# Top-k masked token fusion followed by residual self-attention over image tokens

A Trainium2 kernel in raw Bass, and a series of changes to it. Each change is traced through the code, then its result is given.

The kernel loads 16 images of 128 channels by 256 tokens into `tok` as eight pairs, each with its own semaphore `x_in[i]`, and computes density logits on TensorE and a top-25 mask on VectorE. `fuse(i)` multiplies the combined projection by a pair of `tok`, using `float32r` high and low parts of both, `fused_out(i)` adds the bias `c_col` on ScalarE, and `token_step(i)` copies the fused values into `tok` where the broadcast mask is set. Query and key projections are split into three bfloat16 parts, written to `parts_dram` and read back as `q_stack` and `k_stack` for the score matmuls. Attention then runs per image with alternating buffers: scores, row maximum, shifted transposed scores, exponential, weighted values, normalisation, transpose and residual addition. Each engine has its own queue, and explicit semaphores with counted waits order the queues against each other.

## The inputs

The reference program's inputs, by name, type and shape:

~~~text
x: float32 [16, 128, 16, 16]
L0_conv_text_emb: float32 [192]
L0_conv_density_w: float32 [128]
L0_conv_density_b: float32 []
L0_conv_sparse_w: float32 [64, 128]
L0_conv_sparse_b: float32 [64]
L0_conv_text_w: float32 [64, 192]
L0_conv_text_b: float32 [64]
L0_conv_out_w: float32 [128, 64]
L0_conv_out_b: float32 [128]
L1_conv_Wq: float32 [16, 128]
L1_conv_bq: float32 [16]
L1_conv_Wk: float32 [16, 128]
L1_conv_bk: float32 [16]
L1_conv_Wv: float32 [128, 128]
L1_conv_bv: float32 [128]
L1_conv_gamma: float32 [1]
~~~

## The kernel

This version passes the check below.

~~~python
from contextlib import ExitStack
import concourse.bass as bass
from concourse import mybir
from concourse.alu_op_type import AluOpType as ALU
ACT = mybir.ActivationFunctionType
AX = mybir.AxisListType
F32 = mybir.dt.float32
F32R = mybir.dt.float32r
BF16 = mybir.dt.bfloat16
U32 = mybir.dt.uint32
TOPK = 25
SIGMOID_IS_ONE = 16.635532
SIGMOID_IS_ZERO = -88.72284
TAKEN = -3.0e38
QUERY_PARTS = [0, 1, 2, 0, 1, 0]
KEY_PARTS = [0, 0, 0, 1, 1, 2]
STACK_RUNS = [(0, 3, 0, 0), (3, 2, 0, 1), (5, 1, 0, 2)]
def parameter_columns(C, E, T, D):
    widths = [("density_w", 1), ("density_b", 1), ("gamma", 1), ("bv", 1), ("out_b", 1), ("bqk", 1),
              ("wvT", C), ("wqkT", 2 * D), ("outwT", C), ("sparse_w", C), ("sparse_b", 1), ("text_b", 1),
              ("text_wT", 2 * E), ("emb", 2)]
    at, columns = 0, {}
    for name, width in widths:
        columns[name] = slice(at, at + width)
        at += width
    return columns, at
def sparse_fusion_attention(nc, x, params, E, T, D, out):
    B, C, H, W = x.shape
    HW = H * W
    QUAD = 32
    GB = 128 // QUAD
    G = B // GB
    PB = 2
    NP = B // PB
    JC = HW // 128
    NS = len(QUERY_PARTS)
    K = NS * D
    STACK_LOADS = [[0], [1], [2, 3]]
    HB = B // 2
    VC = C + 1
    assert C == 128 and 2 * D == QUAD and B == G * GB
    COLS, PAR_COLS = parameter_columns(C, E, T, D)
    PAR_EARLY = COLS["outwT"].start
    parts_dram = nc.dram_tensor("parts_dram", (3, 2, D, B, HW), BF16, kind="Internal").ap()
    part_write = parts_dram.rearrange("t s d b n -> t b (s d) n")
    part_read = parts_dram.rearrange("t s d b n -> s t d (b n)")
    x_view = x.rearrange("b c h w -> c b (h w)")
    out_view = out.rearrange("b c h w -> c b (h w)")
    with ExitStack() as ctx:
        def sb(name, shape, dt=F32):
            return ctx.enter_context(nc.sbuf_tensor(name, shape, dt))
        def sem(name):
            return ctx.enter_context(nc.semaphore(name))
        bank = [ctx.enter_context(nc.psum_tensor(f"bank{i}", [128, 512], F32)) for i in range(8)]
        def block_of(name, rows):
            return par[0:rows, COLS[name]]
        tok = sb("tok", [128, B, HW])
        fused = sb("fused", [128, B, HW])
        x_high = sb("x_high", [128, B, HW], F32R)
        x_low = sb("x_low", [128, B, HW], F32R)
        par = sb("par", [128, PAR_COLS])
        density_w_col, density_b_col = block_of("density_w", C), block_of("density_b", 128)
        gamma_col, bv_col, out_b_col = block_of("gamma", C), block_of("bv", C), block_of("out_b", C)
        bqk_col = block_of("bqk", 128)
        wvT_raw, wqkT, outwT = block_of("wvT", C), block_of("wqkT", C), block_of("outwT", E)
        sparse_rows = block_of("sparse_w", E)
        sparse_b_col, text_b_col = block_of("sparse_b", E), block_of("text_b", E)
        text_wT, emb_cols = block_of("text_wT", T // 2), block_of("emb", T // 2)
        wvT = sb("wvT", [C, C])
        gbv = sb("gbv", [C, 1])
        fuseT_high = sb("fuseT_high", [C, C], F32R)
        fuseT_low = sb("fuseT_low", [C, C], F32R)
        e_sum = sb("e_sum", [E, 1])
        c_col = sb("c_col", [C, 1])
        dens_w = sb("dens_w", [C, 2, QUAD])
        ident = sb("ident", [128, 128])
        key_a = sb("key_a", [128, 2, HW])
        key_b = sb("key_b", [128, 2, HW])
        top8 = sb("top8", [128, 8])
        last8 = sb("last8", [128, 8])
        mask = sb("mask", [128, 2, HW], BF16)
        sel = sb("sel", [128, HB, 128], BF16)
        rem1 = sb("rem1", [128, 2, HW])
        parts = sb("parts", [128, G, 3, HW], BF16)
        q_stack = sb("q_stack", [K, B, HW], BF16)
        k_stack = sb("k_stack", [K, B, HW], BF16)
        val = sb("val", [128, B, JC, VC])
        ones = sb("ones", [128, 128], BF16)
        neg_max = sb("neg_max", [128, 2, JC])
        shift = sb("shift", [128, 2, JC, 128], BF16)
        ew = sb("ew", [128, 2, JC, HW])
        rsum = sb("rsum", [128, 2, JC])
        att = sb("att", [128, 2, JC, C])
        x_in = [sem(f"x_in{i}") for i in range(NP)]
        high_ready = sem("high_ready")
        low_ready_dve = sem("low_ready_dve")
        low_ready_pool = sem("low_ready_pool")
        fuse_high_ready = sem("fuse_high_ready")
        par_in = [sem("par_in0"), sem("par_in1")]
        dens_w_zero = sem("dens_w_zero")
        dens_w_ready = sem("dens_w_ready")
        ident_zero = sem("ident_zero")
        ident_ready = sem("ident_ready")
        sel_zero = sem("sel_zero")
        const_ready = sem("const_ready")
        wvT_ready = sem("wvT_ready")
        fuse_done = sem("fuse_done")
        fuse_ready = sem("fuse_ready")
        text_done = sem("text_done")
        text_ready = sem("text_ready")
        c_done = sem("c_done")
        c_ready = sem("c_ready")
        logits_done = sem("logits_done")
        keys_ready = sem("keys_ready")
        topk_step = sem("topk_step")
        mask_ready = sem("mask_ready")
        fused_done = sem("fused_done")
        fused_ready = sem("fused_ready")
        bcast_done = sem("bcast_done")
        tok_ready = sem("tok_ready")
        qk_done = sem("qk_done")
        qk_ready = sem("qk_ready")
        p0_ready = sem("p0_ready")
        r1_ready = sem("r1_ready")
        p1_ready = sem("p1_ready")
        p2_ready = sem("p2_ready")
        parts_out = [sem(f"parts_out{n}") for n in range(len(STACK_LOADS))]
        stack_in = [sem(f"stack_in{n}") for n in range(len(STACK_LOADS))]
        val_done = sem("val_done")
        val_ready = sem("val_ready")
        s_done = sem("s_done")
        max_ready = sem("max_ready")
        shift_ready = sem("shift_ready")
        st_done = sem("st_done")
        ew_ready = sem("ew_ready")
        att_done = sem("att_done")
        rsum_ready = sem("rsum_ready")
        att_ready = sem("att_ready")
        back_done = sem("back_done")
        res_ready = sem("res_ready")
        stored = sem("stored")
        LOW_DVE = 3
        block = ctx.enter_context(nc.Block())
        @block.sync
        def _(sp):
            sp.dma_start(par[:, 0:PAR_EARLY], params[:, 0:PAR_EARLY]).then_inc(par_in[0], 16)
            for i in range(NP):
                sp.dma_start(tok[:, PB * i:PB * (i + 1), :],
                             x_view[:, PB * i:PB * (i + 1), :]).then_inc(x_in[i], 16)
                if i == 0:
                    sp.dma_start(par[:, PAR_EARLY:], params[:, PAR_EARLY:]).then_inc(par_in[1], 16)
            for n, groups in enumerate(STACK_LOADS):
                for t, ready in enumerate((p0_ready, p1_ready, p2_ready)):
                    for g in groups:
                        sp.wait_ge(ready, g + 1)
                        sp.dma_start(part_write[t, GB * g:GB * (g + 1)], parts[:, g, t, :]
                                     ).then_inc(parts_out[n], 16)
                sp.wait_ge(parts_out[n], 16 * 3 * len(groups))
                lo, hi = GB * groups[0], GB * (groups[-1] + 1)
                for first, blocks, q, k in STACK_RUNS:
                    rows = slice(D * first, D * (first + blocks))
                    sp.dma_start(q_stack[rows, lo:hi, :], part_read[0, q:q + blocks, :, HW * lo:HW * hi]
                                 ).then_inc(stack_in[n], 16)
                    sp.dma_start(k_stack[rows, lo:hi, :],
                                 part_read[1, k:k + 1, :, HW * lo:HW * hi].to_broadcast(
                                     [blocks, D, HW * (hi - lo)])).then_inc(stack_in[n], 16)
            with sp.Fori(0, B) as b:
                sp.wait_ge(res_ready, b + 1)
                sp.dma_start(out_view[:, b, :], tok[:, b, :]).then_inc(stored, 16)
            sp.wait_ge(stored, 16 * B)
        @block.gpsimd
        def _(pool):
            pool.memset(sel[:], 0.0).then_inc(sel_zero, 1)
            pool.wait_ge(sel_zero, 1)
            sel_view = sel[:].rearrange("p (g j) n -> p g j n", j=GB)
            pool.affine_select(out=sel_view, in_=sel_view, compare_op=ALU.not_equal, fill=1.0, base=0,
                               pattern=[[-1, 2], [-QUAD, GB], [0, 128]], channel_multiplier=1)
            pool.memset(ones[:], 1.0)
            pool.memset(val[:, :, :, C:VC], 1.0).then_inc(const_ready, 1)
            pool.memset(ident[:], 0.0).then_inc(ident_zero, 1)
            pool.wait_ge(ident_zero, 1)
            pool.affine_select(out=ident[:], in_=ident[:], compare_op=ALU.not_equal, fill=1.0, base=0,
                               pattern=[[-1, 128]], channel_multiplier=1).then_inc(ident_ready, 1)
            for i in range(LOW_DVE, NP):
                pair = slice(PB * i, PB * (i + 1))
                pool.wait_ge(high_ready, i + 1)
                pool.tensor_tensor(x_low[:, pair, :], tok[:, pair, :], x_high[:, pair, :].bitcast(F32),
                                   ALU.subtract).then_inc(low_ready_pool, 1)
            for g in range(G):
                pool.wait_ge(p1_ready, g + 1)
                pool.tensor_tensor(parts[:, g, 2, :], rem1[:, g % 2, :], parts[:, g, 1, :], ALU.subtract
                                   ).then_inc(p2_ready, 1)
            def shift_step(b, s, reused):
                pool.wait_ge(max_ready, b + 1)
                if reused:
                    pool.wait_ge(st_done, b - 1)
                pool.tensor_tensor(shift[:, s], ident[:].unsqueeze(1).to_broadcast([128, JC, 128]),
                                   neg_max[:, s, :].unsqueeze(2).to_broadcast([128, JC, 128]),
                                   ALU.mult).then_inc(shift_ready, 1)
            pool.wait_ge(ident_ready, 1)
            shift_step(0, 0, False)
            shift_step(1, 1, False)
            with pool.Fori(1, B // 2) as i:
                shift_step(2 * i, 0, True)
                shift_step(2 * i + 1, 1, True)
        @block.scalar
        def _(act):
            def high(i):
                act.wait_ge(x_in[i], 16)
                act.copy(x_high[:, PB * i:PB * (i + 1), :], tok[:, PB * i:PB * (i + 1), :]
                         ).then_inc(high_ready, 1)
            for i in range(NP // 2):
                high(i)
            act.wait_ge(par_in[0], 16)
            act.wait_ge(c_done, 1)
            act.activation(c_col[:], bank[7][:, 0:1], ACT.Identity, bias=out_b_col).then_inc(c_ready, 1)
            act.wait_ge(c_ready, 1)
            def fused_out(i):
                act.wait_ge(fused_done, i + 1)
                act.activation(fused[:, PB * i:PB * (i + 1), :],
                               bank[1 + i % 2][:].rearrange("p (b n) -> p b n", b=PB),
                               ACT.Identity, bias=c_col[:]).then_inc(fused_ready, 1)
            def first_part(g):
                act.wait_ge(qk_done, g + 1)
                act.activation(parts[:, g, 0, :], bank[5 + g % 2][:, 0:HW], ACT.Identity, bias=bqk_col
                               ).then_inc(p0_ready, 1)
            def second_part(g):
                act.wait_ge(r1_ready, g + 1)
                act.copy(parts[:, g, 1, :], rem1[:, g % 2, :]).then_inc(p1_ready, 1)
            def val_out(i):
                act.wait_ge(val_done, i + 1)
                act.copy(val[:, PB * i:PB * (i + 1), :, 0:C],
                         bank[7 * (1 - i % 2)][:].rearrange("p (b j n) -> p b j n", b=PB, j=JC)
                         ).then_inc(val_ready, 1)
            for i in range(NP // 2):
                fused_out(i)
                high(NP // 2 + i)
            fused_out(4)
            fused_out(5)
            first_part(0)
            fused_out(6)
            first_part(1)
            second_part(0)
            second_part(1)
            fused_out(7)
            act.wait_ge(const_ready, 1)
            for i in range(NP // 2):
                val_out(i)
            first_part(2)
            first_part(3)
            second_part(2)
            second_part(3)
            def exp_step(b, s, reused):
                act.wait_ge(st_done, b + 1)
                if reused:
                    act.wait_ge(att_done, b - 1)
                act.activation(ew[:, s], bank[3 + s][:].rearrange("p (j n) -> p j n", j=JC), ACT.Exp
                               ).then_inc(ew_ready, 1)
            val_out(4)
            val_out(5)
            exp_step(0, 0, False)
            val_out(6)
            exp_step(1, 1, False)
            val_out(7)
            with act.Fori(1, B // 2) as i:
                exp_step(2 * i, 0, True)
                exp_step(2 * i + 1, 1, True)
        @block.vector
        def _(dve):
            steps = [0]
            def chain(ins):
                steps[0] += 1
                ins.then_inc(topk_step, 1)
                dve.wait_ge(topk_step, steps[0])
            dve.memset(dens_w[:], 0.0).then_inc(dens_w_zero, 1)
            dve.memset(last8[:], TAKEN)
            dve.wait_ge(dens_w_zero, 1)
            dve.wait_ge(par_in[0], 16)
            for g in range(2):
                last = dve.tensor_copy(dens_w[:, g, g:g + 1], density_w_col)
            last.then_inc(dens_w_ready, 1)
            dve.tensor_scalar(wvT[:], wvT_raw, gamma_col, None, ALU.mult)
            dve.tensor_tensor(gbv[:], bv_col, gamma_col, ALU.mult).then_inc(wvT_ready, 1)
            dve.wait_ge(par_in[1], 16)
            dve.wait_ge(text_done, 1)
            dve.tensor_scalar(e_sum[:], bank[7][0:E, 0:1], sparse_b_col, text_b_col, ALU.add, ALU.add
                              ).then_inc(text_ready, 1)
            dve.wait_ge(fuse_done, 1)
            dve.tensor_copy(fuseT_high[:], bank[6][:, 0:C]).then_inc(fuse_high_ready, 1)
            dve.wait_ge(fuse_high_ready, 1)
            dve.tensor_tensor(fuseT_low[:], bank[6][:, 0:C], fuseT_high[:].bitcast(F32), ALU.subtract
                              ).then_inc(fuse_ready, 1)
            for i in range(LOW_DVE):
                pair = slice(PB * i, PB * (i + 1))
                dve.wait_ge(high_ready, i + 1)
                dve.tensor_tensor(x_low[:, pair, :], tok[:, pair, :], x_high[:, pair, :].bitcast(F32),
                                  ALU.subtract).then_inc(low_ready_dve, 1)
            def keys_out(h):
                dve.wait_ge(logits_done, h + 1)
                chain(dve.tensor_scalar(key_b[:, h], bank[5 * h][:, 0:HW], density_b_col, SIGMOID_IS_ONE,
                                        ALU.add, ALU.min))
                dve.tensor_scalar(key_a[:, h], key_b[:, h], SIGMOID_IS_ZERO, None, ALU.max
                                  ).then_inc(keys_ready, 1)
                dve.wait_ge(keys_ready, h + 1)
            def top_k(h):
                keys, free = key_a[:, h], key_b[:, h]
                for _ in range(TOPK // 8):
                    chain(dve.max(top8[:], keys))
                    chain(dve.match_replace(out=free, in_to_replace=top8[:], in_values=keys,
                                            imm_value=TAKEN))
                    keys, free = free, keys
                chain(dve.max(top8[:], keys))
                chain(dve.tensor_copy(last8[:, 0:TOPK % 8], top8[:, 0:TOPK % 8]))
                chain(dve.match_replace(out=free, in_to_replace=last8[:], in_values=keys,
                                        imm_value=TAKEN))
                dve.tensor_scalar(mask[:, h], free, TAKEN, None, ALU.is_equal).then_inc(mask_ready, 1)
            def token_step(i):
                pair = slice(PB * i, PB * (i + 1))
                dve.wait_ge(fused_ready, i + 1)
                dve.wait_ge(bcast_done, i + 1)
                dve.copy_predicated(tok[:, pair, :],
                                    bank[3 + i % 2][:].rearrange("p (b n) -> p b n", b=PB).bitcast(U32),
                                    fused[:, pair, :]).then_inc(tok_ready, 1)
            def remainder(g):
                dve.wait_ge(p0_ready, g + 1)
                if g >= 2:
                    dve.wait_ge(p2_ready, g - 1)
                dve.scalar_tensor_tensor(out=rem1[:, g % 2, :], in0=bank[5 + g % 2][:, 0:HW],
                                         scalar=bqk_col, in1=parts[:, g, 0, :],
                                         op0=ALU.add, op1=ALU.subtract).then_inc(r1_ready, 1)
            keys_out(0)
            top_k(0)
            token_step(0)
            token_step(1)
            keys_out(1)
            token_step(2)
            token_step(3)
            remainder(0)
            remainder(1)
            top_k(1)
            for i in range(NP // 2, NP):
                token_step(i)
            remainder(2)
            remainder(3)
            def max_step(b, s):
                dve.wait_ge(s_done, b + 1)
                dve.tensor_reduce(neg_max[:, s, :], bank[1 + s][:].rearrange("p (c n) -> p c n", c=JC),
                                  axis=AX.X, op=ALU.max, negate=True).then_inc(max_ready, 1)
            def norm_step(b, s):
                o = bank[5 + s][:].rearrange("p (c n) -> p c n", c=JC)
                dve.wait_ge(att_done, b + 1)
                dve.reciprocal(rsum[:, s, :], o[:, :, C]).then_inc(rsum_ready, 1)
                dve.wait_ge(rsum_ready, b + 1)
                dve.tensor_tensor(att[:, s], o[:, :, 0:C],
                                  rsum[:, s, :].unsqueeze(2).to_broadcast([128, JC, C]),
                                  ALU.mult).then_inc(att_ready, 1)
            def result_step(b, s):
                dve.wait_ge(back_done, b + 1)
                dve.scalar_tensor_tensor(out=tok[:, b, :], in0=bank[7 * (1 - s)][:, 0:HW],
                                         scalar=gbv[:], in1=tok[:, b, :],
                                         op0=ALU.add, op1=ALU.add).then_inc(res_ready, 1)
            dve.wait_ge(wvT_ready, 1)
            for b in range(4):
                max_step(b, b % 2)
            norm_step(0, 0)
            max_step(4, 0)
            norm_step(1, 1)
            result_step(0, 0)
            with dve.Fori(1, B // 2 - 2) as i:
                for s in range(2):
                    max_step(2 * i + s + 3, 1 - s)
                    norm_step(2 * i + s, s)
                    result_step(2 * i + s - 1, 1 - s)
            for b in range(B - 4, B):
                if b + 3 < B:
                    max_step(b + 3, (b + 3) % 2)
                norm_step(b, b % 2)
                result_step(b - 1, (b - 1) % 2)
            result_step(B - 1, (B - 1) % 2)
        @block.tensor
        def _(pe):
            def density(g):
                for j in range(GB):
                    if j % PB == 0:
                        pe.wait_ge(x_in[(GB * g + j) // PB], 16)
                    last = pe.matmul(bank[5 * (g // 2)][QUAD * j:QUAD * (j + 1), 0:HW],
                                     dens_w[:, g % 2, :], tok[:, GB * g + j, :],
                                     start=g % 2 == 0, stop=g % 2 == 1)
                if g % 2 == 1:
                    last.then_inc(logits_done, 1)
            def fuse(i):
                if i >= 2:
                    pe.wait_ge(fused_ready, i - 1)
                pe.wait_ge(high_ready, i + 1)
                if i < LOW_DVE:
                    pe.wait_ge(low_ready_dve, i + 1)
                else:
                    pe.wait_ge(low_ready_pool, i - LOW_DVE + 1)
                for n, (f, v) in enumerate(((fuseT_high, x_high), (fuseT_low, x_high), (fuseT_high, x_low))):
                    last = pe.matmul(bank[1 + i % 2][:], f[:],
                                     v[:, PB * i:PB * (i + 1), :].rearrange("p b n -> p (b n)"),
                                     start=n == 0, stop=n == 2)
                last.then_inc(fused_done, 1)
            pe.wait_ge(dens_w_ready, 1)
            density(0)
            pe.wait_ge(par_in[1], 16)
            for t in range(2):
                last = pe.matmul(bank[7][0:E, 0:1], text_wT[:, E * t:E * (t + 1)], emb_cols[:, t:t + 1],
                                 start=t == 0, stop=t == 1)
            last.then_inc(text_done, 1)
            pe.matmul(bank[6][:, 0:C], sparse_rows, outwT, start=True, stop=True).then_inc(fuse_done, 1)
            density(1)
            pe.wait_ge(text_ready, 1)
            pe.matmul(bank[7][:, 0:1], outwT, e_sum[:], start=True, stop=True).then_inc(c_done, 1)
            pe.wait_ge(fuse_ready, 1)
            fuse(0)
            density(2)
            fuse(1)
            density(3)
            fuse(2)
            fuse(3)
            fuse(4)
            fuse(5)
            def broadcast(i):
                if i >= 2:
                    pe.wait_ge(tok_ready, i - 1)
                for b in range(PB * i, PB * (i + 1)):
                    last = pe.matmul(bank[3 + i % 2][:, HW * (b % PB):HW * (b % PB + 1)],
                                     sel[:, b % HB, :], mask[:, b // HB], start=True, stop=True)
                last.then_inc(bcast_done, 1)
            def project(g):
                if g == 0:
                    pe.wait_ge(keys_ready, 2)
                if g >= 2:
                    pe.wait_ge(r1_ready, g - 1)
                for j in range(GB):
                    if j % PB == 0:
                        pe.wait_ge(tok_ready, (GB * g + j) // PB + 1)
                    last = pe.matmul(bank[5 + g % 2][QUAD * j:QUAD * (j + 1), 0:HW], wqkT,
                                     tok[:, GB * g + j, :], start=True, stop=True)
                last.then_inc(qk_done, 1)
            def values(i):
                if i == 0:
                    pe.wait_ge(c_ready, 1)
                    pe.wait_ge(wvT_ready, 1)
                if i >= 2:
                    pe.wait_ge(val_ready, i - 1)
                for c in range(PB * JC):
                    last = pe.matmul(bank[7 * (1 - i % 2)][:, 128 * c:128 * (c + 1)],
                                     tok[:, PB * i + c // JC, 128 * (c % JC):128 * (c % JC + 1)],
                                     wvT[:], start=True, stop=True)
                last.then_inc(val_done, 1)
            pe.wait_ge(const_ready, 1)
            pe.wait_ge(mask_ready, 1)
            broadcast(0)
            broadcast(1)
            broadcast(2)
            broadcast(3)
            project(0)
            fuse(6)
            project(1)
            fuse(7)
            for i in range(NP // 2):
                values(i)
            pe.wait_ge(mask_ready, 2)
            for i in range(NP // 2, NP):
                broadcast(i)
            project(2)
            project(3)
            def scores(b, s):
                for c in range(JC):
                    last = pe.matmul(bank[1 + s][:, HW * c:HW * (c + 1)],
                                     q_stack[:, b, 128 * c:128 * (c + 1)], k_stack[:, b, :],
                                     start=True, stop=True)
                last.then_inc(s_done, 1)
            def scores_transposed(b, s, reused):
                pe.wait_ge(shift_ready, b + 1)
                if reused:
                    pe.wait_ge(ew_ready, b - 1)
                sh = shift[:, s].rearrange("p c n -> p (c n)")
                pe.matmul(bank[3 + s][:], ones[:], sh.unsqueeze(1).to_broadcast([128, JC, HW]),
                          start=True, stop=False)
                for c in range(JC):
                    last = pe.matmul(bank[3 + s][:, HW * c:HW * (c + 1)],
                                     k_stack[:, b, 128 * c:128 * (c + 1)], q_stack[:, b, :],
                                     start=False, stop=c == JC - 1)
                last.then_inc(st_done, 1)
            def attend(b, s, reused):
                pe.wait_ge(ew_ready, b + 1)
                if reused:
                    pe.wait_ge(att_ready, b - 1)
                for c in range(JC):
                    for j in range(JC):
                        last = pe.matmul(bank[5 + s][:, HW * c:HW * c + VC],
                                         ew[:, s, j, 128 * c:128 * (c + 1)], val[:, b, j, :],
                                         start=j == 0, stop=j == JC - 1)
                last.then_inc(att_done, 1)
            def back(b, s, reused):
                pe.wait_ge(att_ready, b + 1)
                if reused:
                    pe.wait_ge(res_ready, b - 1)
                for c in range(JC):
                    last = pe.transpose(bank[7 * (1 - s)][:, 128 * c:128 * (c + 1)], att[:, s, c, :],
                                        ident[:])
                last.then_inc(back_done, 1)
            def step(b, s):
                scores_transposed(b + 1, 1 - s, True)
                scores(b + 3, 1 - s)
                attend(b, s, True)
                back(b - 1, 1 - s, True)
            values(4)
            pe.wait_ge(stack_in[0], 16 * 2 * len(STACK_RUNS))
            pe.wait_ge(fused_ready, NP)
            scores(0, 0)
            scores(1, 1)
            values(5)
            scores_transposed(0, 0, False)
            scores(2, 0)
            values(6)
            scores_transposed(1, 1, False)
            scores(3, 1)
            values(7)
            pe.wait_ge(r1_ready, G)
            pe.wait_ge(val_ready, NP)
            pe.wait_ge(ident_ready, 1)
            attend(0, 0, False)
            scores_transposed(2, 0, True)
            pe.wait_ge(stack_in[1], 16 * 2 * len(STACK_RUNS))
            scores(4, 0)
            attend(1, 1, False)
            back(0, 0, False)
            with pe.Fori(1, HB // 2 - 2) as i:
                step(2 * i, 0)
                step(2 * i + 1, 1)
            step(HB - 4, 0)
            pe.wait_ge(stack_in[2], 16 * 2 * len(STACK_RUNS))
            step(HB - 3, 1)
            with pe.Fori(HB // 2 - 1, B // 2 - 2) as i:
                step(2 * i, 0)
                step(2 * i + 1, 1)
            step(B - 4, 0)
            for b in range(B - 3, B):
                if b + 1 < B:
                    scores_transposed(b + 1, (b + 1) % 2, True)
                attend(b, b % 2, True)
                back(b - 1, (b - 1) % 2, True)
            back(B - 1, 1, True)
_OUTS = [((16, 128, 16, 16), 'float32')]
def kernel(x, L0_conv_text_emb, L0_conv_density_w, L0_conv_density_b, L0_conv_sparse_w, L0_conv_sparse_b,
           L0_conv_text_w, L0_conv_text_b, L0_conv_out_w, L0_conv_out_b, L1_conv_Wq, L1_conv_bq, L1_conv_Wk,
           L1_conv_bk, L1_conv_Wv, L1_conv_bv, L1_conv_gamma):
    import numpy as _np
    import concourse.bacc as _bacc
    from concourse import mybir as _mybir
    from concourse.bass_utils import run_bass_kernel_spmd as _run
    C, E, T, D = x.shape[1], L0_conv_sparse_w.shape[0], L0_conv_text_w.shape[1], L1_conv_Wq.shape[0]
    columns, width = parameter_columns(C, E, T, D)
    params = _np.zeros((128, width), _np.float32)
    a = _np.asarray
    params[:, columns["density_w"]] = a(L0_conv_density_w)[:, None]
    params[:, columns["density_b"]] = a(L0_conv_density_b)
    params[:, columns["gamma"]] = a(L1_conv_gamma)[0]
    params[:, columns["bv"]] = a(L1_conv_bv)[:, None]
    params[:, columns["out_b"]] = a(L0_conv_out_b)[:, None]
    for row in range(0, 128, 2 * D):
        params[row:row + D, columns["bqk"]] = a(L1_conv_bq)[:, None]
        params[row + D:row + 2 * D, columns["bqk"]] = a(L1_conv_bk)[:, None]
    params[:, columns["wvT"]] = a(L1_conv_Wv).T
    first = columns["wqkT"].start
    params[:, first:first + D] = a(L1_conv_Wq).T
    params[:, first + D:first + 2 * D] = a(L1_conv_Wk).T
    params[0:E, columns["outwT"]] = a(L0_conv_out_w).T
    params[0:E, columns["sparse_w"]] = a(L0_conv_sparse_w)
    params[0:E, columns["sparse_b"]] = a(L0_conv_sparse_b)[:, None]
    params[0:E, columns["text_b"]] = a(L0_conv_text_b)[:, None]
    for t in range(2):
        first = columns["text_wT"].start + E * t
        params[0:T // 2, first:first + E] = a(L0_conv_text_w)[:, T // 2 * t:T // 2 * (t + 1)].T
        params[0:T // 2, columns["emb"].start + t] = a(L0_conv_text_emb)[T // 2 * t:T // 2 * (t + 1)]
    nc = _bacc.Bacc("TRN2", target_bir_lowering=False, num_devices=1)
    arrays = {"in_x_dram": _np.ascontiguousarray(x), "in_params_dram": params}
    ins = [nc.dram_tensor(name, v.shape, _mybir.dt.from_np(v.dtype), kind="ExternalInput").ap()
           for name, v in arrays.items()]
    outs = [nc.dram_tensor(f"out_{i}_dram", shape, _mybir.dt.from_np(_np.dtype(dtype)), kind="ExternalOutput").ap()
            for i, (shape, dtype) in enumerate(_OUTS)]
    sparse_fusion_attention(nc, *ins, E, T, D, *outs)
    r = _run(nc, [arrays], core_ids=[0])
    got = tuple(r.results[0][f"out_{i}_dram"] for i in range(len(_OUTS)))
    return got[0]
~~~

## The check

Each version is built for the chip and then run in the instruction-level simulator with its race detector on. The run must end, and the outputs must be finite and agree with the reference within bounds. A version can fail by a data race (a PSUM bank conflict among them), a semaphore race, a deadlock, NaN or inf, wrong values, a read of memory that it has not written, or a refusal by the build. The simulator fills memory that was never written with NaN and refuses most reads of bytes that still belong to an earlier tile.

## Change 1, to the kernel above

~~~diff
--- before.py
+++ after.py
@@ -5,7 +5,6 @@
 ACT = mybir.ActivationFunctionType
 AX = mybir.AxisListType
 F32 = mybir.dt.float32
-F32R = mybir.dt.float32r
 BF16 = mybir.dt.bfloat16
 U32 = mybir.dt.uint32
 TOPK = 25
@@ -56,8 +55,6 @@
             return par[0:rows, COLS[name]]
         tok = sb("tok", [128, B, HW])
         fused = sb("fused", [128, B, HW])
-        x_high = sb("x_high", [128, B, HW], F32R)
-        x_low = sb("x_low", [128, B, HW], F32R)
         par = sb("par", [128, PAR_COLS])
         density_w_col, density_b_col = block_of("density_w", C), block_of("density_b", 128)
         gamma_col, bv_col, out_b_col = block_of("gamma", C), block_of("bv", C), block_of("out_b", C)
@@ -68,8 +65,7 @@
         text_wT, emb_cols = block_of("text_wT", T // 2), block_of("emb", T // 2)
         wvT = sb("wvT", [C, C])
         gbv = sb("gbv", [C, 1])
-        fuseT_high = sb("fuseT_high", [C, C], F32R)
-        fuseT_low = sb("fuseT_low", [C, C], F32R)
+        fuseT = sb("fuseT", [C, C])
         e_sum = sb("e_sum", [E, 1])
         c_col = sb("c_col", [C, 1])
         dens_w = sb("dens_w", [C, 2, QUAD])
@@ -92,10 +88,6 @@
         rsum = sb("rsum", [128, 2, JC])
         att = sb("att", [128, 2, JC, C])
         x_in = [sem(f"x_in{i}") for i in range(NP)]
-        high_ready = sem("high_ready")
-        low_ready_dve = sem("low_ready_dve")
-        low_ready_pool = sem("low_ready_pool")
-        fuse_high_ready = sem("fuse_high_ready")
         par_in = [sem("par_in0"), sem("par_in1")]
         dens_w_zero = sem("dens_w_zero")
         dens_w_ready = sem("dens_w_ready")
@@ -139,7 +131,6 @@
         back_done = sem("back_done")
         res_ready = sem("res_ready")
         stored = sem("stored")
-        LOW_DVE = 3
         block = ctx.enter_context(nc.Block())
         @block.sync
         def _(sp):
@@ -181,11 +172,6 @@
             pool.wait_ge(ident_zero, 1)
             pool.affine_select(out=ident[:], in_=ident[:], compare_op=ALU.not_equal, fill=1.0, base=0,
                                pattern=[[-1, 128]], channel_multiplier=1).then_inc(ident_ready, 1)
-            for i in range(LOW_DVE, NP):
-                pair = slice(PB * i, PB * (i + 1))
-                pool.wait_ge(high_ready, i + 1)
-                pool.tensor_tensor(x_low[:, pair, :], tok[:, pair, :], x_high[:, pair, :].bitcast(F32),
-                                   ALU.subtract).then_inc(low_ready_pool, 1)
             for g in range(G):
                 pool.wait_ge(p1_ready, g + 1)
                 pool.tensor_tensor(parts[:, g, 2, :], rem1[:, g % 2, :], parts[:, g, 1, :], ALU.subtract
@@ -205,12 +191,6 @@
                 shift_step(2 * i + 1, 1, True)
         @block.scalar
         def _(act):
-            def high(i):
-                act.wait_ge(x_in[i], 16)
-                act.copy(x_high[:, PB * i:PB * (i + 1), :], tok[:, PB * i:PB * (i + 1), :]
-                         ).then_inc(high_ready, 1)
-            for i in range(NP // 2):
-                high(i)
             act.wait_ge(par_in[0], 16)
             act.wait_ge(c_done, 1)
             act.activation(c_col[:], bank[7][:, 0:1], ACT.Identity, bias=out_b_col).then_inc(c_ready, 1)
@@ -234,7 +214,6 @@
                          ).then_inc(val_ready, 1)
             for i in range(NP // 2):
                 fused_out(i)
-                high(NP // 2 + i)
             fused_out(4)
             fused_out(5)
             first_part(0)
@@ -286,15 +265,7 @@
             dve.tensor_scalar(e_sum[:], bank[7][0:E, 0:1], sparse_b_col, text_b_col, ALU.add, ALU.add
                               ).then_inc(text_ready, 1)
             dve.wait_ge(fuse_done, 1)
-            dve.tensor_copy(fuseT_high[:], bank[6][:, 0:C]).then_inc(fuse_high_ready, 1)
-            dve.wait_ge(fuse_high_ready, 1)
-            dve.tensor_tensor(fuseT_low[:], bank[6][:, 0:C], fuseT_high[:].bitcast(F32), ALU.subtract
-                              ).then_inc(fuse_ready, 1)
-            for i in range(LOW_DVE):
-                pair = slice(PB * i, PB * (i + 1))
-                dve.wait_ge(high_ready, i + 1)
-                dve.tensor_tensor(x_low[:, pair, :], tok[:, pair, :], x_high[:, pair, :].bitcast(F32),
-                                  ALU.subtract).then_inc(low_ready_dve, 1)
+            dve.tensor_copy(fuseT[:], bank[6][:, 0:C]).then_inc(fuse_ready, 1)
             def keys_out(h):
                 dve.wait_ge(logits_done, h + 1)
                 chain(dve.tensor_scalar(key_b[:, h], bank[5 * h][:, 0:HW], density_b_col, SIGMOID_IS_ONE,
@@ -391,16 +362,9 @@
             def fuse(i):
                 if i >= 2:
                     pe.wait_ge(fused_ready, i - 1)
-                pe.wait_ge(high_ready, i + 1)
-                if i < LOW_DVE:
-                    pe.wait_ge(low_ready_dve, i + 1)
-                else:
-                    pe.wait_ge(low_ready_pool, i - LOW_DVE + 1)
-                for n, (f, v) in enumerate(((fuseT_high, x_high), (fuseT_low, x_high), (fuseT_high, x_low))):
-                    last = pe.matmul(bank[1 + i % 2][:], f[:],
-                                     v[:, PB * i:PB * (i + 1), :].rearrange("p b n -> p (b n)"),
-                                     start=n == 0, stop=n == 2)
-                last.then_inc(fused_done, 1)
+                pe.matmul(bank[1 + i % 2][:], fuseT[:],
+                          tok[:, PB * i:PB * (i + 1), :].rearrange("p b n -> p (b n)"),
+                          start=True, stop=True).then_inc(fused_done, 1)
             pe.wait_ge(dens_w_ready, 1)
             density(0)
             pe.wait_ge(par_in[1], 16)
~~~

The change removes the `float32r` high and low splits with their semaphores, and `fuse` becomes one float32 matmul of a single `fuseT` against `tok`. Two things are to be checked: whether every `fuse(i)` read of `tok` follows a tensor-queue wait on that pair's `x_in`, and whether `token_step(i)` overwrites that pair of `tok` only after `fuse(i)` has finished reading it.

`density(g)` waits for `x_in[(GB * g + j) // PB]` to reach 16 at `j` 0 and 2. With `GB` 4 and `PB` 2, `density(0)` covers pairs 0 and 1, `density(1)` pairs 2 and 3, `density(2)` pairs 4 and 5, `density(3)` pairs 6 and 7. The tensor queue runs `density(0)`, `density(1)`, `fuse(0)`, `density(2)`, `fuse(1)`, `density(3)`, then `fuse(2)` to `fuse(5)`, and later, among broadcasts and projections, `fuse(6)` and `fuse(7)`. Each pair's wait stands ahead of its `fuse`, and `pe.wait_ge(fuse_ready, 1)` stands between the copy into `fuseT` and `fuse(0)`.

`token_step(i)` waits for `fused_ready` at `i + 1`. `fused_out(i)` raises it after waiting for `fused_done` at `i + 1`, and that increment is attached to the matmul of `fuse(i)`. The Trainium skill's PSUM page says such an increment fires on completion, so the read of that pair is over before the overwrite. The density read of the pair precedes it on a queue whose matmuls complete in program order. The output is 2 × 256 float32 values, one bank, and `fused_ready` at `i - 1` frees that bank for reuse.

Verdict: it passes the check.

Result: the version passed the check.

## Change 2, to the kernel above

~~~diff
--- before.py
+++ after.py
@@ -234,7 +234,6 @@
                          ).then_inc(val_ready, 1)
             for i in range(NP // 2):
                 fused_out(i)
-                high(NP // 2 + i)
             fused_out(4)
             fused_out(5)
             first_part(0)
~~~

The change deletes the call `high(NP // 2 + i)` from the scalar queue's loop over `fused_out(i)`. Two things are to be checked: whether `high_ready` still reaches every count that `fuse` and the gpsimd `x_low` loop wait for, and whether the second half of `x_high` is written before its readers use it.

`high(i)` carries the increment of `high_ready`, and the scalar queue now calls it only in `for i in range(NP // 2)`, so with `NP` 8 the count stops at 4. `fuse(i)` waits for `i + 1`, up to 8, and the gpsimd loop from `LOW_DVE` 3 waits for 4, 5, 6, 7 and 8. Its pass for pair 3 proceeds, and its pass for pair 4 parks on 5. On the tensor queue `fuse(0)` to `fuse(3)` complete. `fuse(4)` passes its wait for `fused_ready` at 3, then parks on `high_ready` at 5.

The writes of pairs 4 to 7 of `x_high` are gone, but every reader of them stands behind one of these waits, so the stall is met before any unwritten byte is read.

The scalar queue finishes `fused_out(3)` and enters `fused_out(4)`, which waits for `fused_done` at 5. Only `fuse(4)` would supply that fifth increment, and it is parked. VectorE stops in `token_step(0)` on `bcast_done`, because `broadcast(0)` follows `fuse(5)`. The sync queue stops on `p0_ready`, because `first_part(0)` follows `fused_out(5)`. No queue can advance.

Verdict: it deadlocks.

Result: the version deadlocked.

~~~text
DeadlockException: Deadlock detected!
simulate(): machine quiescent with 22 timeline(s) still parked — deadlock:
  core 0 I-146: parked on SemWait { wait: SyncWait { sync_type: semaphore, id: 108, ant_name: Some("high_ready"), wait_mode: sem_ge_imm, wait_value: Some(5), wait_reg: None }, receive_overhead_ns: 35 }
  core 0 I-148: parked on DeviceAcquire { device: Engine { engine: Pool, component: WAIT_STAGE }, role: OTHER, parts: DeviceParts { mask: 65535, mode: 0 } }
  core 0 I-150: parked on DeviceAcquire { device: Engine { engine: Pool, component: WAIT_STAGE }, role: OTHER, parts: DeviceParts { mask: 65535, mode: 0 } }
  core 0 I-152: parked on DeviceAcquire { device: Engine { engine: Pool, component: WAIT_STAGE }, role: OTHER, parts: DeviceParts { mask: 65535, mode: 0 } }
[cut]
~~~

## Change 3, on top of change 1

~~~diff
--- before.py
+++ after.py
@@ -191,10 +191,6 @@
                 shift_step(2 * i + 1, 1, True)
         @block.scalar
         def _(act):
-            act.wait_ge(par_in[0], 16)
-            act.wait_ge(c_done, 1)
-            act.activation(c_col[:], bank[7][:, 0:1], ACT.Identity, bias=out_b_col).then_inc(c_ready, 1)
-            act.wait_ge(c_ready, 1)
             def fused_out(i):
                 act.wait_ge(fused_done, i + 1)
                 act.activation(fused[:, PB * i:PB * (i + 1), :],
~~~

The change removes four lines that open the scalar queue: the waits on `par_in[0]` and `c_done`, the activation that writes `c_col`, and the wait on `c_ready`. Two things are to be checked: whether `c_col` is written before `fused_out` reads it as its bias, and whether `c_ready` reaches the count that `values(0)` waits for.

`fused_out(i)` passes `bias=c_col[:]` to its activation, so ScalarE reads all 128 values of `c_col`. The line taken out, `act.activation(c_col[:], bank[7][:, 0:1], ACT.Identity, bias=out_b_col)`, is the one that writes them; the remaining uses of the name are its allocation and this bias. `fused_out(0)` now heads the scalar queue behind `act.wait_ge(fused_done, i + 1)`, a wait for 1. `fuse(0)` supplies it after the tensor queue has passed `dens_w_ready`, the `x_in` and `par_in[1]` waits, `text_ready` and `fuse_ready`, none of which ScalarE raises. The wait clears, and the activation reads a bias column that was never written.

`c_ready` had its single increment on the same removed line, so its count stays 0 while `values(0)` waits for 1. That second fault would park the tensor queue, but it lies later: `values(0)` follows `fuse(2)`, which waits for `fused_ready` at 1, the increment of `fused_out(0)` itself. The unwritten `c_col` is therefore read first.

Verdict: it reads memory that it has not written, or goes out of bounds.

Result: the version read memory that it had not written, or went out of bounds.

~~~text
RuntimeError: Attempt to read data for sbuf tensor c_col (id: 13) accessed memory that's uninitialized
~~~
